# GNN kernel: separate completion semaphores for the two broadcast loads of the sort, and position look-ups begun in the mask phase, ahead of layer 0

A Trainium2 kernel in raw Bass, reviewed for correctness before it was run.

## The reference

~~~python
import numpy as np
import jax
import jax.numpy as jnp
def _softmax(x, axis=-1):
    return jax.nn.softmax(x, axis=axis)
def _gelu(x):
    return jax.nn.gelu(x, approximate=True)
def _silu(x):
    return jax.nn.silu(x)
def _sigmoid(x):
    return jax.nn.sigmoid(x)
def _layernorm(x, axis=-1, eps=1e-05):
    m = jnp.mean(x, axis=axis, keepdims=True)
    v = jnp.var(x, axis=axis, keepdims=True)
    return (x - m) / jnp.sqrt(v + eps)
def _scatter_add(tgt, idx, src, axis=0):
    return tgt.at[idx].add(src)
def _segment_sum(src, seg, n):
    return jax.ops.segment_sum(src, seg, n)
kernel_name = 'mk_gnn_resnorm_d1_gnn_r64_4ea468'
def setup_inputs(seed: int=0):
    np.random.seed(seed)
    _w = jnp.asarray
    def _rec_inputs():
        import jax
        import jax.numpy as jnp
        _gk = jax.random.key(seed)
        x = -8.776e-05 + 1 * jax.random.normal(jax.random.fold_in(_gk, 1), (100000, 256), jnp.float32)
        src = jax.random.randint(jax.random.fold_in(_gk, 2), (25000,), 0, 100000, jnp.int32)
        dst = jax.random.randint(jax.random.fold_in(_gk, 3), (25000,), 0, 100000, jnp.int32)
        _o = jnp.argsort(dst, stable=True)
        src = src[_o]
        dst = dst[_o]
        return (x, src, dst)
    x, src, dst = _rec_inputs()
    def _L0_gnn_setup():
        import jax, jax.numpy as jnp
        import numpy as np
        N_NODES = 20000
        N_EDGES = 5000
        D = 256
        N_LAYERS = 3
        BN_EPS = 1e-05
        key = jax.random.key(seed)
        ks = jax.random.split(key, 5)
        x = jax.random.normal(ks[0], (N_NODES, D), dtype=jnp.float32)
        src = jax.random.randint(ks[1], (N_EDGES,), 0, N_NODES)
        dst = jax.random.randint(ks[2], (N_EDGES,), 0, N_NODES)
        scale = 1.0 / np.sqrt(D)
        thetas = jax.random.normal(ks[3], (N_LAYERS, D, D), dtype=jnp.float32) * scale
        phis = jax.random.normal(ks[4], (N_LAYERS, D, D), dtype=jnp.float32) * scale
        gammas = jnp.ones((N_LAYERS, D), dtype=jnp.float32)
        betas = jnp.zeros((N_LAYERS, D), dtype=jnp.float32)
        return {'x': x, 'src': src, 'dst': dst, 'thetas': thetas, 'phis': phis, 'gammas': gammas, 'betas': betas}
    _L0_gnn_all = _L0_gnn_setup()
    _L0_gnn_in = {k: v for k, v in _L0_gnn_all.items() if k in ('thetas', 'phis', 'gammas', 'betas')}
    del _L0_gnn_all
    return {'x': x, 'src': src, 'dst': dst, 'L0_gnn_thetas': _L0_gnn_in['thetas'], 'L0_gnn_phis': _L0_gnn_in['phis'], 'L0_gnn_gammas': _L0_gnn_in['gammas'], 'L0_gnn_betas': _L0_gnn_in['betas']}
def reference(x, src, dst, L0_gnn_thetas, L0_gnn_phis, L0_gnn_gammas, L0_gnn_betas):
    import jax
    import jax.numpy as jnp
    def _L0_gnn_ref(x, src, dst, thetas, phis, gammas, betas):
        import jax, jax.numpy as jnp
        import numpy as np
        N_NODES = 20000
        N_EDGES = 5000
        D = 256
        N_LAYERS = 3
        BN_EPS = 1e-05
        N = x.shape[0]
        for l in range(thetas.shape[0]):
            xi = x[src]
            xj = x[dst]
            e = jax.nn.relu((xj - xi) @ thetas[l].T + xi @ phis[l].T)
            agg = jax.ops.segment_max(e, src, num_segments=N)
            agg = jnp.where(agg < -1e+30, 0.0, agg)
            mu = agg.mean(axis=0)
            var = agg.var(axis=0)
            x = jax.nn.relu((agg - mu) * jax.lax.rsqrt(var + BN_EPS) * gammas[l] + betas[l])
        return x
    x = _layernorm(x + _L0_gnn_ref(x, src, dst, L0_gnn_thetas, L0_gnn_phis, L0_gnn_gammas, L0_gnn_betas), axis=-1)
    return x
_drawn_inputs = setup_inputs
def setup_inputs(seed=0):
    import zlib
    import numpy as np
    out = dict(_drawn_inputs(seed))
    spreads = {'L0_gnn_gammas': (1.0, 0.2), 'L0_gnn_betas': (0.0, 0.1)}
    factors = {}
    for name, (base, spread) in spreads.items():
        noise = np.random.default_rng([zlib.crc32(name.encode()), seed]).standard_normal(out[name].shape)
        drawn = base * np.exp(spread * noise) if base else spread * noise
        out[name] = jnp.asarray(drawn.astype(out[name].dtype))
    for name, factor in factors.items():
        out[name] = (out[name] * factor).astype(out[name].dtype)
    return out
~~~

## The kernel before

This version passed the check below.

Parts that the change does not touch are left out, as marked.

~~~python
import concourse.bass as bass
from concourse import mybir
from contextlib import ExitStack
def loop(engine, count, step, peeled=1):
    head = min(peeled, count - 1)
    for i in range(head):
        step(i, i == 0, False)
    if count - 1 > head:
        with engine.Fori(head, count - 1) as i:
            step(i, False, False)
    step(count - 1, count == 1, True)
class Chain:
    def __init__(self, engine, sem):
        self.engine, self.sem, self.base, self.count, self.per_step = engine, sem, 0, 0, None
    def step(self, i):
        if self.per_step is None and self.count:
            self.per_step = self.count
        self.base = 0 if self.per_step is None else i * self.per_step
        self.count = 0
    def mark(self, instruction):
        self.count += 1
        instruction.then_inc(self.sem, 1)
    def after(self):
        self.engine.wait_ge(self.sem, self.base + self.count)
def gnn_program(nc, x, src, dst, thetas, phis, gammas, betas, out):
    f32, i32 = mybir.dt.float32, mybir.dt.int32
    f16, bf16, f32r = mybir.dt.float16, mybir.dt.bfloat16, mybir.dt.float32r
    ALU = mybir.AluOpType
    ACT = mybir.ActivationFunctionType
    AX_X = mybir.AxisListType.X
    P = 128
    N, D = x.shape
    E = src.shape[0]
    LAYERS = thetas.shape[0]
    KD = D // P
    EPS = 1e-5
    EP = -(-E // 1024) * 1024
    NT = EP // P
    TC = NT // 2
    G = 4
    GE = G * P
    STEPS = EP // (2 * GE)
    NG = 2 * STEPS
    LOW = 512
    LOW_BITS = 9
    HC = -(-(N + 1) // (2 * LOW))
    HIGHS = 2 * HC
    PAD_KEY = N
    ABSENT = EP
    START_PENALTY = -2e38
    END_PENALTY = -1e30
    SKIP = float(1 << 20)
    assert HC <= P and TC <= P and D == KD * P and N < (1 << 20)
    BY_DVE = 2
    R = 6
    BLOCK_ROWS = P * R
    PAIRS = R // 2
    BLOCKS = N // BLOCK_ROWS
    BLOCK_STEPS = BLOCKS // 4
    REST = N - BLOCKS * BLOCK_ROWS
    RR = max((r for r in range(2, R + 1, 2) if REST % r == 0 and REST // r <= P), default=0)
    assert (REST == 0 or RR) and STEPS > 6 and BLOCK_STEPS > STEPS
    src_row = nc.dram_tensor("src_row", (EP,), f32).ap()
    high_row = nc.dram_tensor("high_row", (EP,), f32).ap()
    position_table = nc.dram_tensor("position_table", (HIGHS * LOW, 1), i32).ap()
    sorted_meta = nc.dram_tensor("sorted_meta", (EP, 2), i32).ap()
    sorted_row = nc.dram_tensor("sorted_row", (EP + 2,), f32).ap()
    start_row = nc.dram_tensor("start_row", (EP,), bf16).ap()
    end_row = nc.dram_tensor("end_row", (EP,), bf16).ap()
    agg_rows = [nc.dram_tensor(f"agg_rows{l}", (EP + 1, D), f32).ap() for l in range(LAYERS - 1)]
    agg_cols = [nc.dram_tensor(f"agg_cols{l}", (NG, P, KD * GE), f32).ap() for l in range(LAYERS)]
    done_rows = nc.dram_tensor("done_rows", (EP, D), f32).ap()
    whole = ExitStack()
    with whole:
        def sb(name, shape, dt, ctx=whole):
            return ctx.enter_context(nc.sbuf_tensor(name, shape, dt))
        def pb(name, shape, dt, ctx=whole):
            return ctx.enter_context(nc.psum_tensor(name, shape, dt))
        sort_signals, sorting_done = [], ExitStack()
        def signal(name):
            sort_signals.append(sorting_done.enter_context(nc.semaphore(name)))
# ... lines 82 to 96 left out
        with sorting:
# ... lines 98 to 109 left out
            with ExitStack() as ctx:
# ... lines 111 to 118 left out
                s_raw = whole.enter_context(nc.semaphore("s_raw"))
# ... lines 120 to 124 left out
                s_out = whole.enter_context(nc.semaphore("s_out"))
                s_high = signal("s_high")
                loads = [0]
                with nc.Block() as block:
                    @block.sync
                    def _(sp):
# ... lines 131 to 149 left out
                        sp.wait_ge(s_high, 1)
                        sp.dma_start(high_row.rearrange("(c t p) -> t c p", c=2, p=P), high_f[:, :, :]).then_inc(s_out, 16)
                        sp.wait_ge(s_const, 1)
                        for l in range(LAYERS - 1):
# ... lines 154 to 205 left out
            with ExitStack() as ctx:
# ... lines 207 to 220 left out
                s_stored = whole.enter_context(nc.semaphore("s_stored"))
                with nc.Block() as block:
                    @block.vector
                    def _(dve):
# ... lines 225 to 255 left out
                        chain.after()
                        nc.vector.tensor_scalar(table[:], cnt[:], float(ABSENT), None, ALU.add).then_inc(s_table, 1)
                    @block.tensor
                    def _(pe):
# ... lines 260 to 272 left out
                        nc.tensor.matmul(base_ps[:, 1:2], below[0:HC, 0:HC], incl[:, 1, LOW - 1:LOW], start=True, stop=False)
                        nc.tensor.matmul(base_ps[:, 1:2], ones[0:HC, 0:HC], incl[:, 0, LOW - 1:LOW], start=False, stop=True).then_inc(s_base, 1)
                    @block.sync
                    def _(sp):
                        sp.wait_ge(s_table, 1)
                        sp.dma_start(position_table.rearrange("(c h l) o -> h c (l o)", c=2, l=LOW), table[:]).then_inc(s_stored, 16)
                        sp.wait_ge(s_stored, 16)
            with ExitStack() as ctx:
# ... lines 281 to 291 left out
                pos = sb("pos", [P, 2, G], i32, ctx)
                row = sb("row", [P, 2, G, 2], i32, ctx)
                off_rows = sb("off_rows", [HC, 2, GE], f32, ctx)
                off_low = sb("off_low", [P, G - BY_DVE, LOW], f32, ctx)
                found = [pb(f"found{j}", [P, LOW], f32, ctx) for j in range(G)]
                names = ("hi_ready", "lo_ready", "rows_ready", "hot_ready2", "found_ready", "found_used", "next_ready",
                         "pos_ready", "keys_used", "low_ready", "s_act3")
                (hi_ready, lo_ready, rows_ready, hot_ready, found_ready, found_used, next_ready,
                 pos_ready, keys_used, low_ready, s_act) = [signal(n) for n in names]
                keys_in = [whole.enter_context(nc.semaphore(f"keys_in{b}")) for b in range(2)]
                scattered = [whole.enter_context(nc.semaphore(f"scattered{b}")) for b in range(2)]
                with nc.Block() as block:
                    @block.sync
                    def _(sp):
                        def step(i, first, last):
                            for b in range(2):
                                g = 2 * i + b
                                if not first:
                                    sp.wait_ge(keys_used, g - 1)
                                    sp.wait_ge(rows_ready, g - 1)
                                sp.dma_start(keys[:, b, :], src_row[bass.ds(g * GE, GE)].partition_broadcast(P)).then_inc(keys_in[b], 16)
                                sp.dma_start(highs[:, b, :], high_row[bass.ds(g * GE, GE)].partition_broadcast(HC)).then_inc(keys_in[b], 16)
                        loop(sp, STEPS, step)
                    @block.scalar
                    def _(act):
                        chain = Chain(act, s_act)
                        def hots(g, i, b, start2):
                            act.wait_ge(keys_in[b], 32 * i + 32)
                            for c in range(2):
                                ins = nc.scalar.activation(off_rows[:, c, :], highs[:, b, :], ACT.Square, bias=minus_part[0:HC, c:c + 1])
                            chain.mark(ins)
                            for n in range(G - BY_DVE):
                                ins = nc.scalar.activation(off_low[:, n, :], iota_low[:], ACT.Square, bias=minus_low[:, bass.ds(G * g + BY_DVE + n, 1)])
                            chain.mark(ins)
                            chain.after()
                            if not start2:
                                act.wait_ge(found_ready, G * (g - 1))
                            nc.scalar.activation(hot_rows[:, b, :, :], off_rows[:, :, :], ACT.Relu, bias=ones[0:HC, 0:1], scale=-1.0).then_inc(rows_ready, 1)
                            if not start2:
                                act.wait_ge(next_ready, g)
                                act.wait_ge(found_used, G * (g - 1))
                            nc.scalar.activation(hot_low[:, b, BY_DVE:G, :], off_low[:, :, :], ACT.Relu, bias=ones[:, 0:1], scale=-1.0).then_inc(low_ready, 1)
                            act.wait_ge(rows_ready, g + 1)
                            act.wait_ge(low_ready, g + 1)
                        def step(i, first, last):
                            chain.base, chain.count = 2 + 4 * i, 0
                            for b in range(2):
                                g = 2 * i + b
                                act.wait_ge(next_ready, g + 1)
                                if not first:
                                    act.wait_ge(found_ready, G * (g - 1))
                                for c in range(2):
                                    ins = nc.scalar.copy(c_hi[:, b, c, :], counts[c][:, :])
# ... lines 345 to 350 left out
                    def _(pe):
# ... lines 352 to 355 left out
                        def step(i, first, last):
                            for b in range(2):
# ... lines 358 to 366 left out
                                ins.then_inc(next_ready, 1)
                                pe.wait_ge(rows_ready, g + 1)
                                for j in range(G):
                                    if not (first and b == 0):
# ... lines 371 to 380 left out
                    def _(dve):
# ... lines 382 to 401 left out
                        def step(i, first, last):
                            for b in range(2):
# ... lines 404 to 406 left out
                                    dve.wait_ge(found_ready, G * (g - 1))
                                for c in range(2):
                                    ins = nc.vector.tensor_tensor(c_lo[:, b, c, :], counts[c][:, :], c_hi[:, b, c, :], ALU.subtract)
                                ins.then_inc(lo_ready, 1)
                                if not (first and b == 0):
                                    place(g, 1 - b)
                                if not first:
                                    dve.wait_ge(scattered[b], 64 * i)
                                nc.vector.tensor_copy(row[:, b, :, :], meta[:, bass.ds(G * g, G), :])
                                dve.wait_ge(keys_in[b], 32 * i + 32)
                                for j in range(G):
                                    t = G * g + j
                                    wide = (j + 1) * P
                                    ins = nc.vector.scalar_tensor_tensor(junk[:, j, 0:wide], keys[:, b, 0:wide], src_col[:, bass.ds(t, 1)],
                                                                         earlier[:, GE - wide:GE], ALU.is_equal, ALU.mult,
                                                                         accum_out=same[:, b, j:j + 1])
                                ins.then_inc(keys_used, 1)
                                if not (last and b == 1):
                                    hots(g + 1, 1 - b, first and b == 0)
# ... lines 426 to 429 left out
                    def _(pool):
                        def step(i, first, last):
                            for b in range(2):
                                g = 2 * i + b
                                pool.wait_ge(pos_ready, g + 1)
                                pool.nop(nofuse=True)
                                for j in range(G):
                                    nc.gpsimd.indirect_dma_start(sorted_meta[:, :], bass.IndirectOffsetOnAxis(ap=pos[:, b, j:j + 1], axis=0),
                                                                 row[:, b, j, :], None).then_inc(scattered[b], 16)
                        loop(pool, STEPS, step)
                        for b in range(2):
                            pool.wait_ge(scattered[b], 64 * STEPS)
                            pool.nop(nofuse=True)
        layering = ExitStack()
        mask = sb("mask", [P, EP], bf16, layering)
        with ExitStack() as ctx:
            sm = sb("sm", [TC, 2, P, 2], i32, ctx)
            here = sb("here", [TC, 2, P], f32, ctx)
            prev = sb("prev", [TC, 2, P], f32, ctx)
            nxt = sb("nxt", [TC, 2, P], f32, ctx)
            cols = sb("cols", [TC, 3, 2, P], f32, ctx)
            flag = sb("flag", [TC, 2, P], f32, ctx)
            pen = sb("pen", [TC, 2, 2, P], bf16, ctx)
            edge = sb("edge", [1, 2], f32, ctx)
            tp = [pb(f"tq{s}", [P, NT], f32, ctx) for s in range(3)]
            (here_ready, edge_ready, pens_ready, cols_ready, tp_ready, s_dve) = [
                signal(n) for n in ("here_ready", "edge_ready", "pens_ready", "cols_ready", "tp_ready", "s_dve4")]
            m_in, row_out, shift_in, pens_out, mask_in = [whole.enter_context(nc.semaphore(n))
                                                          for n in ("m_in", "row_out", "shift_in", "pens_out", "mask_in")]
            with nc.Block() as block:
                @block.sync
                def _(sp):
                    sp.dma_start(sm[:].rearrange("t c p m -> t c (p m)"), sorted_meta.rearrange("(c t p) m -> t c (p m)", c=2, p=P)).then_inc(m_in, 16)
                    sp.wait_ge(edge_ready, 1)
                    sp.dma_start(sorted_row[0:1].unsqueeze(0), edge[:, 0:1]).then_inc(row_out, 16)
                    sp.dma_start(sorted_row[EP + 1:EP + 2].unsqueeze(0), edge[:, 1:2]).then_inc(row_out, 16)
                    sp.wait_ge(here_ready, 1)
                    sp.dma_start(sorted_row[1:EP + 1].rearrange("(c t p) -> t c p", c=2, p=P), here[:]).then_inc(row_out, 16)
                    sp.wait_ge(row_out, 48)
                    sp.dma_start(prev[:], sorted_row[0:EP].rearrange("(c t p) -> t c p", c=2, p=P)).then_inc(shift_in, 16)
                    sp.dma_start(nxt[:], sorted_row[2:EP + 2].rearrange("(c t p) -> t c p", c=2, p=P)).then_inc(shift_in, 16)
                    sp.wait_ge(pens_ready, 1)
                    sp.dma_start(start_row.rearrange("(c t p) -> t c p", c=2, p=P), pen[:, 0, :, :]).then_inc(pens_out, 16)
                    sp.dma_start(end_row.rearrange("(c t p) -> t c p", c=2, p=P), pen[:, 1, :, :]).then_inc(pens_out, 16)
                    sp.wait_ge(pens_out, 32)
                    sp.dma_start(mask[:], start_row.partition_broadcast(P)).then_inc(mask_in, 16)
                    sp.wait_ge(mask_in, 16)
                @block.vector
                def _(dve):
                    chain = Chain(dve, s_dve)
                    nc.vector.memset(edge[:, 0:1], -1.0)
                    nc.vector.memset(edge[:, 1:2], float(N + 1)).then_inc(edge_ready, 1)
                    dve.wait_ge(m_in, 16)
                    nc.vector.tensor_copy(here[:], sm[:, :, :, 0]).then_inc(here_ready, 1)
                    nc.vector.tensor_copy(cols[:, 1, :, :], sm[:, :, :, 1])
                    dve.wait_ge(here_ready, 1)
                    nc.vector.tensor_scalar(cols[:, 0, :, :], here[:], float(N - 1), None, ALU.min)
                    dve.wait_ge(shift_in, 32)
                    chain.mark(nc.vector.tensor_tensor(prev[:], here[:], prev[:], ALU.not_equal))
                    chain.mark(nc.vector.tensor_tensor(nxt[:], here[:], nxt[:], ALU.is_equal))
                    chain.after()
                    nc.vector.tensor_scalar(pen[:, 0, :, :], prev[:], START_PENALTY, None, ALU.mult)
                    chain.mark(nc.vector.scalar_tensor_tensor(flag[:], here[:], float(N), nxt[:], ALU.is_ge, ALU.max))
                    chain.after()
                    nc.vector.tensor_scalar(pen[:, 1, :, :], flag[:], END_PENALTY, None, ALU.mult).then_inc(pens_ready, 1)
                    nc.vector.scalar_tensor_tensor(cols[:, 2, :, :], flag[:], SKIP, here[:], ALU.mult, ALU.add).then_inc(cols_ready, 1)
                    dve.wait_ge(tp_ready, 1)
                    for s, to in enumerate((gat_src, gat_dst, put_src)):
                        nc.vector.tensor_copy(to[:], tp[s][:, :])
                @block.tensor
                def _(pe):
                    pe.wait_ge(cols_ready, 1)
                    for s in range(3):
                        for c in range(2):
                            ins = nc.tensor.transpose(tp[s][:, c * TC:(c + 1) * TC], cols[:, s, c, :], ident[0:TC, 0:TC])
                    ins.then_inc(tp_ready, 1)
        with nc.Block() as block:
            @block.gpsimd
            def _(pool):
                for spent in sort_signals:
                    pool.sem_clear(spent)
        sorting_done.close()
        w_in, w_t, w_ev, sd_ready, var_ready = [whole.enter_context(nc.semaphore(n)) for n in
                                                ("w_in", "w_t", "w_ev", "sd_ready", "var_ready")]
        ask_ready, pos_kept, *pos_in = [whole.enter_context(nc.semaphore(n)) for n in ("ask_ready", "pos_kept", "pos_in0", "pos_in1")]
        EARLY = 2
        AHEAD = 3
        for layer in range(LAYERS):
            one = layer == 0
            more = layer < LAYERS - 1
            with ExitStack() as ctx:
                L = str(layer)
                w_raw = sb("w_raw" + L, [P, 2, KD, D], f32, ctx)
                w_full = sb("w_full" + L, [P, 2, KD, D], f32, ctx)
                w_high = sb("w_high" + L, [P, 2, KD, D], f32r, ctx)
                w_low = sb("w_low" + L, [P, 2, KD, D], f32r, ctx)
# ... lines 526 to 545 left out
                signals = [whole.enter_context(nc.semaphore(n + L)) for n in names]
                (idx_ready, j_turned, j_high, j_ready, i_high, i_ready, yz_ready, sum_ready,
                 agg_ready, sq_ready, row_turned, row_ready, s_dve) = signals[:13]
                i_turned, (j_full, i_full) = (signals[13], (None, None)) if one else (None, signals[13:])
                j_in, i_in, pen_in, agg_out, row_out = [[whole.enter_context(nc.semaphore(f"{n}{b}_{L}")) for b in range(2)]
                                                        for n in ("j_in", "i_in", "pen_in", "agg_out", "row_out")]
                with nc.Block() as block:
                    @block.gpsimd
                    def _(pool):
                        def keep(i, b):
                            pool.wait_ge(pos_in[b], 64 * i + 64)
                            nc.gpsimd.tensor_copy(gat_pos[:, bass.ds(G * (2 * i + b), G)], told[:, b, :]).then_inc(pos_kept, 1)
                        def look_up(i, start=False):
                            for b in range(2):
                                g = 2 * i + b
                                if not start:
                                    keep(i - 1, b)
                                nc.gpsimd.tensor_copy(ask[:, b, :], gat_dst[:, bass.ds(G * g, G)]).then_inc(ask_ready, 1)
                                pool.wait_ge(ask_ready, g + 1)
                                if not start:
                                    pool.wait_ge(pos_kept, g - 1)
                                pool.nop(nofuse=True)
                                for j in range(G):
                                    nc.gpsimd.indirect_dma_start(told[:, b, j:j + 1], None, position_table[:, :],
                                                                 bass.IndirectOffsetOnAxis(ap=ask[:, b, j:j + 1], axis=0)).then_inc(pos_in[b], 16)
                        def gather(i, first, last):
                            for b in range(2):
                                g = 2 * i + b
                                if layer == 1:
                                    pool.wait_ge(pos_kept, g + 1)
                                if not first:
                                    pool.wait_ge(j_turned, g - 1)
                                    if one:
                                        pool.wait_ge(i_turned, g - 1)
# ... lines 580 to 588 left out
                                for j in range(G):
                                    nc.gpsimd.indirect_dma_start(fresh[:, b, j, :], None, from_[:, :],
                                                                 bass.IndirectOffsetOnAxis(ap=idx[:, b, 0, j:j + 1], axis=0)).then_inc(j_in[b], 16)
                                if one:
                                    for j in range(G):
                                        nc.gpsimd.indirect_dma_start(own[:, b, j, :], None, x[:, :],
                                                                     bass.IndirectOffsetOnAxis(ap=idx[:, b, 1, j:j + 1], axis=0)).then_inc(i_in[b], 16)
                        if layer == 1:
                            gather(0, True, False)
                            for i in range(EARLY, EARLY + AHEAD):
                                look_up(i)
                            with pool.Fori(1, STEPS - EARLY - AHEAD + 1) as i:
                                gather(i, False, False)
                                look_up(i + EARLY + AHEAD - 1)
                            for b in range(2):
                                keep(STEPS - 1, b)
                            with pool.Fori(STEPS - EARLY - AHEAD + 1, STEPS) as i:
                                gather(i, False, False)
                        else:
                            loop(pool, STEPS, gather)
                        if one and more:
                            for i in range(EARLY):
                                look_up(i, i == 0)
                    @block.sync
                    def _(sp):
                        sp.dma_start(w_raw[:, 0, :, :], thetas[layer].rearrange("(m o) i -> o m i", o=P)).then_inc(w_in, 16)
                        sp.dma_start(w_raw[:, 1, :, :], phis[layer].rearrange("(m o) i -> o m i", o=P)).then_inc(w_in, 16)
                        def load_pen(g, b):
                            sp.dma_start(pen[:, b, :], end_row[bass.ds(g * GE, GE)].unsqueeze(0)).then_inc(pen_in[b], 16)
                        def load_own(g, b):
                            if not one:
                                sp.dma_start(own[:, b, :, :].rearrange("p a d -> p (a d)"),
                                             agg_cols[layer - 1][bass.ds(g, 1), :, :].rearrange("a p f -> p (a f)")).then_inc(i_in[b], 16)
                        for b in range(2):
                            load_own(b, b)
                            load_pen(b, b)
                        def store_rows(g, b):
                            sp.wait_ge(row_ready, g + 1)
                            sp.dma_start(agg_rows[layer][bass.ds(g * GE, GE), :].rearrange("(a p) d -> p a d", p=P), rows[:, b, :, :]).then_inc(row_out[b], 16)
                        def store_cols(g, b):
                            sp.wait_ge(agg_ready, 2 * g + 2)
# ... lines 630 to 649 left out
                        for b in range(2):
                            if more:
                                sp.wait_ge(row_out[b], 16 * STEPS)
                            sp.wait_ge(agg_out[b], 16 * STEPS)
                    @block.tensor
                    def _(pe):
                        pe.wait_ge(w_in, 32 * (layer + 1))
                        for s in range(2):
# ... lines 658 to 662 left out
                            ins.then_inc(w_t, 1)
                        def turn(rows_, b, signal):
                            for j in range(G):
                                for k in range(KD):
                                    ins = nc.tensor.transpose(xt_ps[:, k, j * P:(j + 1) * P], rows_[:, b, j, k * P:(k + 1) * P], ident[:])
                            ins.then_inc(signal, 1)
                        def turn_j(g, i, b, start):
                            pe.wait_ge(j_in[b], 64 * i + 64)
# ... lines 671 to 720 left out
                    @block.scalar
                    def _(act):
                        def columns(g, i, b, start2):
                            act.wait_ge(j_turned, g + 1)
                            if not start2:
                                act.wait_ge(yz_ready, 2 * g - 2)
                            if one:
                                nc.scalar.copy(x_high[:, b, 0, :, :], xt_ps[:, :, :]).then_inc(j_high, 1)
                                act.wait_ge(i_turned, g + 1)
                                nc.scalar.copy(x_high[:, b, 1, :, :], xt_ps[:, :, :]).then_inc(i_high, 1)
                                return
                            for k in range(KD):
                                ins = nc.scalar.activation(x_full[:, b, 0, k, :], xt_ps[:, k, :], ACT.Relu, bias=bn_b[:, k:k + 1], scale=bn_a[:, k:k + 1])
                            ins.then_inc(j_full, 1)
                            act.wait_ge(i_in[b], 16 * i + 16)
                            own_k = own[:, b, :, :].rearrange("p a d -> p (a d)")
                            for k in range(KD):
                                ins = nc.scalar.activation(x_full[:, b, 1, k, :], own_k[:, k * GE:(k + 1) * GE], ACT.Relu, bias=bn_b[:, k:k + 1], scale=bn_a[:, k:k + 1])
                            ins.then_inc(i_full, 1)
                            act.wait_ge(j_full, g + 1)
                            nc.scalar.copy(x_high[:, b, 0, :, :], x_full[:, b, 0, :, :]).then_inc(j_high, 1)
                            act.wait_ge(i_full, g + 1)
                            nc.scalar.copy(x_high[:, b, 1, :, :], x_full[:, b, 1, :, :]).then_inc(i_high, 1)
                        for b in range(2):
                            columns(b, 0, b, True)
                        def step(i, first, last):
                            for b in range(2):
# ... lines 748 to 750 left out
                                for m in range(KD):
                                    act.wait_ge(sum_ready, 2 * g + m + 1)
                                    if not first and m == 0:
                                        if more:
                                            act.wait_ge(row_turned, g - 1)
                                        act.wait_ge(agg_out[b], 16 * i)
                                    nc.scalar.activation(agg[:, b, m, :], summ[:, b, m, :], ACT.Relu,
                                                         accum_out=sums[:, 0, m, bass.ds(g, 1)]).then_inc(agg_ready, 1)
                                    act.wait_ge(agg_ready, 2 * g + m + 1)
                                    nc.scalar.activation(sq[:], agg[:, b, m, :], ACT.Square,
                                                         accum_out=sums[:, 1, m, bass.ds(g, 1)]).then_inc(sq_ready, 1)
                        loop(act, STEPS, step)
                        act.wait_ge(var_ready, layer + 1)
                        nc.scalar.activation(stat[:, 3, :], stat[:, 2, :], ACT.Sqrt).then_inc(sd_ready, 1)
                    @block.vector
                    def _(dve):
# ... lines 767 to 815 left out
                        if more:
                            dve.wait_ge(row_turned, NG)
                            dve.wait_ge(row_out[1], 16 * (STEPS - 1))
                            nc.vector.tensor_copy(rows[:, 1, :, :], row_ps[:, :, :]).then_inc(row_ready, 1)
                        dve.wait_ge(sq_ready, 2 * NG)
                        base_count = chain.base + chain.count
                        n = [base_count]
                        def link(ins):
                            n[0] += 1
                            ins.then_inc(s_dve, 1)
                            dve.wait_ge(s_dve, n[0])
                        for s in range(2):
                            link(nc.vector.tensor_reduce(stat[:, s, :], sums[:, s, :, :], AX_X, ALU.add))
# ... lines 829 to 838 left out
        with ExitStack() as ctx:
# ... lines 840 to 860 left out
            (spread_ready, spread_turned, base_ready, s_dve, added_b, added_f, aggr_b, aggr_f, sd_b, sd_f,
             norm_b, norm_f, y_b, y_f, act_ready, idx_ready) = [whole.enter_context(nc.semaphore(n + "_o")) for n in names]
            x_in, out_done = [[whole.enter_context(nc.semaphore(f"{n}{k}")) for k in range(4)] for n in ("x_in", "out_done")]
            own_in, xs_in, done_out = [[whole.enter_context(nc.semaphore(f"{n}{b}_o")) for b in range(2)]
# ... lines 865 to 867 left out
            tail = [(P, R)] * (BLOCKS - 4 * BLOCK_STEPS) + ([(REST // RR, RR)] if REST else [])
            def stages(engine, step, tail_step, edges_over=lambda: None):
                step(0, True, False, True, True)
                with engine.Fori(1, STEPS - 1) as i:
# ... lines 872 to 880 left out
            with nc.Block() as block:
                @block.sync
                def _(sp):
# ... lines 884 to 889 left out
                    def load_own(g, b):
                        sp.dma_start(own[:, b, :, :].rearrange("p k f -> p (k f)"),
                                     agg_cols[LAYERS - 1][bass.ds(g, 1), :, :].rearrange("a p f -> p (a f)")).then_inc(own_in[b], 16)
                    def store(i, k, np_=P, r_=R):
                        sp.wait_ge(y_b, PAIRS * (4 * i + k + 1))
                        if np_ == P and r_ == R:
                            to = out_blocks[bass.ds(4 * i + k, 1), :, :].rearrange("a p f -> p (a f)")
                        else:
                            to = out[N - REST:N, :].rearrange("(p r) d -> p (r d)", r=RR)
                        sp.dma_start(to, xout[0:np_, k, 0:r_, :].rearrange("p r d -> p (r d)")).then_inc(out_done[k], 16)
                    for b in range(2):
                        load_own(b, b)
                    for k in range(4):
                        load(0, k)
                    def store_group(g, b):
                        sp.wait_ge(y_f, g + 1)
                        sp.dma_start(done_rows[bass.ds(g * GE, GE), :].rearrange("(a p) d -> p a d", p=P), yf[:, b, :, :]).then_inc(done_out[b], 16)
                    def step(i, first, last, edges, ahead):
                        for k in range(4):
# ... lines 909 to 925 left out
                    for b in range(2):
                        sp.wait_ge(done_out[b], 16 * STEPS)
                @block.gpsimd
                def _(pool):
                    def step(i, first, last):
                        for b in range(2):
                            g = 2 * i + b
                            if not first:
                                pool.wait_ge(added_f, g - 1)
                                pool.nop(nofuse=True)
                            nc.gpsimd.tensor_copy(idx[:, b, :], gat_src[:, bass.ds(G * g, G)]).then_inc(idx_ready, 1)
                            pool.wait_ge(idx_ready, g + 1)
                            pool.nop(nofuse=True)
                            for j in range(G):
                                nc.gpsimd.indirect_dma_start(xs[:, b, j, :], None, x[:, :],
                                                             bass.IndirectOffsetOnAxis(ap=idx[:, b, j:j + 1], axis=0)).then_inc(xs_in[b], 16)
                    loop(pool, STEPS, step)
                @block.tensor
# ... lines 944 to 980 left out
                def _(dve):
# ... lines 982 to 1000 left out
                    def factors(kind, n, s, ps, aggr_, sd_, y_, norm_, np_, r_, base):
# ... lines 1002 to 1014 left out
                        chain.after()
                        nc.vector.tensor_scalar(sd[0:np_, s, 0:r_], aggr[0:np_, s, 0:r_, 1], EPS, None, ALU.add).then_inc(aggr_, 1)
                        dve.wait_ge(sd_, n + 1)
                        if base:
# ... lines 1019 to 1027 left out
                    MARKS = 3
# ... lines 1029 to 1039 left out
                @block.scalar
                def _(act):
                    def normalise(kind, n, s, ps, to, aggr_, sd_, norm_, np_, r_, freed):
                        _, _, sd, rstd, shift = work[kind]
# ... lines 1044 to 1076 left out
        with ExitStack() as ctx:
            SLOTS = 2
            yo = sb("yo", [P, SLOTS, G, D], f32, ctx)
            idx = sb("idx_p", [P, SLOTS, G], i32, ctx)
            idx_ready = whole.enter_context(nc.semaphore("idx_ready_p"))
            yo_in, put = [[whole.enter_context(nc.semaphore(f"{n}{b}_p")) for b in range(SLOTS)] for n in ("yo_in", "put")]
# ... lines 1083 to 1113 left out
_INS = ['x', 'src', 'dst', 'L0_gnn_thetas', 'L0_gnn_phis', 'L0_gnn_gammas', 'L0_gnn_betas']
def kernel(**inputs):
# ... lines 1116 to 1121 left out
    for name in _INS:
        a = _np.ascontiguousarray(inputs[name])
        arrays[f"in_{name}_dram"] = a
        args.append(nc.dram_tensor(f"in_{name}_dram", a.shape, _mybir.dt.from_np(a.dtype), kind="ExternalInput").ap())
    args.append(nc.dram_tensor("out_0_dram", inputs['x'].shape, _mybir.dt.float32, kind="ExternalOutput").ap())
# ... lines 1127 to 1130 left out
~~~

## The change

The counting sort loads two broadcast rows per group. Giving `highs` its own semaphore lets ScalarE start its one-hot rows without waiting for VectorE to release `keys`. The destination column of the sorted edges is now transposed on its own as soon as it is read, so GpSimd can start the `position_table` look-ups while the mask is still being built. The look-ups for layer 1 are then split over the mask phase, the end of layer 0 and layer 1 itself, with `LEAD` steps done before the steady loop.

~~~diff
--- before.py
+++ after.py
@@ -297,27 +297,28 @@
                 names = ("hi_ready", "lo_ready", "rows_ready", "hot_ready2", "found_ready", "found_used", "next_ready",
                          "pos_ready", "keys_used", "low_ready", "s_act3")
                 (hi_ready, lo_ready, rows_ready, hot_ready, found_ready, found_used, next_ready,
                  pos_ready, keys_used, low_ready, s_act) = [signal(n) for n in names]
-                keys_in = [whole.enter_context(nc.semaphore(f"keys_in{b}")) for b in range(2)]
+                keys_in, highs_in = [[whole.enter_context(nc.semaphore(f"{n}{b}")) for b in range(2)] for n in ("keys_in", "highs_in")]
                 scattered = [whole.enter_context(nc.semaphore(f"scattered{b}")) for b in range(2)]
                 with nc.Block() as block:
                     @block.sync
                     def _(sp):
                         def step(i, first, last):
                             for b in range(2):
                                 g = 2 * i + b
                                 if not first:
+                                    sp.wait_ge(rows_ready, g - 1)
+                                sp.dma_start(highs[:, b, :], high_row[bass.ds(g * GE, GE)].partition_broadcast(HC)).then_inc(highs_in[b], 16)
+                                if not first:
                                     sp.wait_ge(keys_used, g - 1)
-                                    sp.wait_ge(rows_ready, g - 1)
                                 sp.dma_start(keys[:, b, :], src_row[bass.ds(g * GE, GE)].partition_broadcast(P)).then_inc(keys_in[b], 16)
-                                sp.dma_start(highs[:, b, :], high_row[bass.ds(g * GE, GE)].partition_broadcast(HC)).then_inc(keys_in[b], 16)
                         loop(sp, STEPS, step)
                     @block.scalar
                     def _(act):
                         chain = Chain(act, s_act)
                         def hots(g, i, b, start2):
-                            act.wait_ge(keys_in[b], 32 * i + 32)
+                            act.wait_ge(highs_in[b], 16 * i + 16)
                             for c in range(2):
                                 ins = nc.scalar.activation(off_rows[:, c, :], highs[:, b, :], ACT.Square, bias=minus_part[0:HC, c:c + 1])
                             chain.mark(ins)
                             for n in range(G - BY_DVE):
@@ -412,9 +413,9 @@
                                     place(g, 1 - b)
                                 if not first:
                                     dve.wait_ge(scattered[b], 64 * i)
                                 nc.vector.tensor_copy(row[:, b, :, :], meta[:, bass.ds(G * g, G), :])
-                                dve.wait_ge(keys_in[b], 32 * i + 32)
+                                dve.wait_ge(keys_in[b], 16 * i + 16)
                                 for j in range(G):
                                     t = G * g + j
                                     wide = (j + 1) * P
                                     ins = nc.vector.scalar_tensor_tensor(junk[:, j, 0:wide], keys[:, b, 0:wide], src_col[:, bass.ds(t, 1)],
@@ -439,8 +440,27 @@
                         loop(pool, STEPS, step)
                         for b in range(2):
                             pool.wait_ge(scattered[b], 64 * STEPS)
                             pool.nop(nofuse=True)
+        IN_MASKS, AFTER_LAYER_0, IN_LAYER_1 = [min(n, (STEPS - 2) // 4) for n in (4, 2, 3)]
+        LEAD = IN_MASKS + AFTER_LAYER_0 + IN_LAYER_1
+        ask_ready, pos_kept, *pos_in = [whole.enter_context(nc.semaphore(n)) for n in ("ask_ready", "pos_kept", "pos_in0", "pos_in1")]
+        def keep(i, b):
+            nc.gpsimd.wait_ge(pos_in[b], 64 * i + 64)
+            nc.gpsimd.tensor_copy(gat_pos[:, bass.ds(G * (2 * i + b), G)], told[:, b, :]).then_inc(pos_kept, 1)
+        def look_up(i, start=False):
+            for b in range(2):
+                g = 2 * i + b
+                if not start:
+                    keep(i - 1, b)
+                nc.gpsimd.tensor_copy(ask[:, b, :], gat_dst[:, bass.ds(G * g, G)]).then_inc(ask_ready, 1)
+                nc.gpsimd.wait_ge(ask_ready, g + 1)
+                if not start:
+                    nc.gpsimd.wait_ge(pos_kept, g - 1)
+                nc.gpsimd.nop(nofuse=True)
+                for j in range(G):
+                    nc.gpsimd.indirect_dma_start(told[:, b, j:j + 1], None, position_table[:, :],
+                                                 bass.IndirectOffsetOnAxis(ap=ask[:, b, j:j + 1], axis=0)).then_inc(pos_in[b], 16)
         layering = ExitStack()
         mask = sb("mask", [P, EP], bf16, layering)
         with ExitStack() as ctx:
             sm = sb("sm", [TC, 2, P, 2], i32, ctx)
@@ -451,10 +471,11 @@
             flag = sb("flag", [TC, 2, P], f32, ctx)
             pen = sb("pen", [TC, 2, 2, P], bf16, ctx)
             edge = sb("edge", [1, 2], f32, ctx)
             tp = [pb(f"tq{s}", [P, NT], f32, ctx) for s in range(3)]
-            (here_ready, edge_ready, pens_ready, cols_ready, tp_ready, s_dve) = [
-                signal(n) for n in ("here_ready", "edge_ready", "pens_ready", "cols_ready", "tp_ready", "s_dve4")]
+            (here_ready, edge_ready, pens_ready, cols_ready, tp_ready, s_dve, dst_ready, dst_turned, dst_cols) = [
+                signal(n) for n in ("here_ready", "edge_ready", "pens_ready", "cols_ready", "tp_ready", "s_dve4", "dst_ready", "dst_turned",
+                                    "dst_cols")]
             m_in, row_out, shift_in, pens_out, mask_in = [whole.enter_context(nc.semaphore(n))
                                                           for n in ("m_in", "row_out", "shift_in", "pens_out", "mask_in")]
             with nc.Block() as block:
                 @block.sync
@@ -480,11 +501,13 @@
                     nc.vector.memset(edge[:, 0:1], -1.0)
                     nc.vector.memset(edge[:, 1:2], float(N + 1)).then_inc(edge_ready, 1)
                     dve.wait_ge(m_in, 16)
                     nc.vector.tensor_copy(here[:], sm[:, :, :, 0]).then_inc(here_ready, 1)
-                    nc.vector.tensor_copy(cols[:, 1, :, :], sm[:, :, :, 1])
+                    nc.vector.tensor_copy(cols[:, 1, :, :], sm[:, :, :, 1]).then_inc(dst_ready, 1)
                     dve.wait_ge(here_ready, 1)
                     nc.vector.tensor_scalar(cols[:, 0, :, :], here[:], float(N - 1), None, ALU.min)
+                    dve.wait_ge(dst_turned, 1)
+                    nc.vector.tensor_copy(gat_dst[:], tp[1][:, :]).then_inc(dst_cols, 1)
                     dve.wait_ge(shift_in, 32)
                     chain.mark(nc.vector.tensor_tensor(prev[:], here[:], prev[:], ALU.not_equal))
                     chain.mark(nc.vector.tensor_tensor(nxt[:], here[:], nxt[:], ALU.is_equal))
                     chain.after()
@@ -492,29 +515,35 @@
                     chain.mark(nc.vector.scalar_tensor_tensor(flag[:], here[:], float(N), nxt[:], ALU.is_ge, ALU.max))
                     chain.after()
                     nc.vector.tensor_scalar(pen[:, 1, :, :], flag[:], END_PENALTY, None, ALU.mult).then_inc(pens_ready, 1)
                     nc.vector.scalar_tensor_tensor(cols[:, 2, :, :], flag[:], SKIP, here[:], ALU.mult, ALU.add).then_inc(cols_ready, 1)
-                    dve.wait_ge(tp_ready, 1)
-                    for s, to in enumerate((gat_src, gat_dst, put_src)):
+                    dve.wait_ge(tp_ready, 2)
+                    for s, to in ((0, gat_src), (2, put_src)):
                         nc.vector.tensor_copy(to[:], tp[s][:, :])
                 @block.tensor
                 def _(pe):
-                    pe.wait_ge(cols_ready, 1)
-                    for s in range(3):
+                    def turn(s, signal_):
                         for c in range(2):
                             ins = nc.tensor.transpose(tp[s][:, c * TC:(c + 1) * TC], cols[:, s, c, :], ident[0:TC, 0:TC])
-                    ins.then_inc(tp_ready, 1)
+                        ins.then_inc(signal_, 1)
+                    pe.wait_ge(dst_ready, 1)
+                    turn(1, dst_turned)
+                    pe.wait_ge(cols_ready, 1)
+                    turn(0, tp_ready)
+                    turn(2, tp_ready)
+                @block.gpsimd
+                def _(pool):
+                    pool.wait_ge(dst_cols, 1)
+                    for i in range(IN_MASKS):
+                        look_up(i, i == 0)
         with nc.Block() as block:
             @block.gpsimd
             def _(pool):
                 for spent in sort_signals:
                     pool.sem_clear(spent)
         sorting_done.close()
         w_in, w_t, w_ev, sd_ready, var_ready = [whole.enter_context(nc.semaphore(n)) for n in
                                                 ("w_in", "w_t", "w_ev", "sd_ready", "var_ready")]
-        ask_ready, pos_kept, *pos_in = [whole.enter_context(nc.semaphore(n)) for n in ("ask_ready", "pos_kept", "pos_in0", "pos_in1")]
-        EARLY = 2
-        AHEAD = 3
         for layer in range(LAYERS):
             one = layer == 0
             more = layer < LAYERS - 1
             with ExitStack() as ctx:
@@ -551,24 +580,8 @@
                                                         for n in ("j_in", "i_in", "pen_in", "agg_out", "row_out")]
                 with nc.Block() as block:
                     @block.gpsimd
                     def _(pool):
-                        def keep(i, b):
-                            pool.wait_ge(pos_in[b], 64 * i + 64)
-                            nc.gpsimd.tensor_copy(gat_pos[:, bass.ds(G * (2 * i + b), G)], told[:, b, :]).then_inc(pos_kept, 1)
-                        def look_up(i, start=False):
-                            for b in range(2):
-                                g = 2 * i + b
-                                if not start:
-                                    keep(i - 1, b)
-                                nc.gpsimd.tensor_copy(ask[:, b, :], gat_dst[:, bass.ds(G * g, G)]).then_inc(ask_ready, 1)
-                                pool.wait_ge(ask_ready, g + 1)
-                                if not start:
-                                    pool.wait_ge(pos_kept, g - 1)
-                                pool.nop(nofuse=True)
-                                for j in range(G):
-                                    nc.gpsimd.indirect_dma_start(told[:, b, j:j + 1], None, position_table[:, :],
-                                                                 bass.IndirectOffsetOnAxis(ap=ask[:, b, j:j + 1], axis=0)).then_inc(pos_in[b], 16)
                         def gather(i, first, last):
                             for b in range(2):
                                 g = 2 * i + b
                                 if layer == 1:
@@ -594,22 +607,22 @@
                                         nc.gpsimd.indirect_dma_start(own[:, b, j, :], None, x[:, :],
                                                                      bass.IndirectOffsetOnAxis(ap=idx[:, b, 1, j:j + 1], axis=0)).then_inc(i_in[b], 16)
                         if layer == 1:
                             gather(0, True, False)
-                            for i in range(EARLY, EARLY + AHEAD):
+                            for i in range(LEAD - IN_LAYER_1, LEAD):
                                 look_up(i)
-                            with pool.Fori(1, STEPS - EARLY - AHEAD + 1) as i:
+                            with pool.Fori(1, STEPS - LEAD + 1) as i:
                                 gather(i, False, False)
-                                look_up(i + EARLY + AHEAD - 1)
+                                look_up(i + LEAD - 1)
                             for b in range(2):
                                 keep(STEPS - 1, b)
-                            with pool.Fori(STEPS - EARLY - AHEAD + 1, STEPS) as i:
+                            with pool.Fori(STEPS - LEAD + 1, STEPS) as i:
                                 gather(i, False, False)
                         else:
                             loop(pool, STEPS, gather)
                         if one and more:
-                            for i in range(EARLY):
-                                look_up(i, i == 0)
+                            for i in range(IN_MASKS, LEAD - IN_LAYER_1):
+                                look_up(i)
                     @block.sync
                     def _(sp):
                         sp.dma_start(w_raw[:, 0, :, :], thetas[layer].rearrange("(m o) i -> o m i", o=P)).then_inc(w_in, 16)
                         sp.dma_start(w_raw[:, 1, :, :], phis[layer].rearrange("(m o) i -> o m i", o=P)).then_inc(w_in, 16)
~~~

## The check

The check is the build for the chip, then a run in the instruction-level simulator with its race detector on. The run must end, and the outputs must be finite and agree with the reference within bounds. The ways it can end:

A. it passes
B. a data race: two accesses to the same memory (SBUF, PSUM or DRAM) that nothing orders, a PSUM bank conflict among them
C. a semaphore race: a wait that different increments can meet, or an increment or clear that is not ordered with a wait and can change what the wait sees
D. deadlock or hang: instructions wait on each other for ever, whether the build finds the cycle, the simulator stops, or the run times out
E. NaN or inf turns up in an output or on the way
F. wrong values: finite, but they differ from the reference by more than the check allows
G. a read of memory that was never written or still holds another tile's data, or an access out of bounds
H. the build refuses the kernel: no space, an operand or instruction that the hardware rules do not allow, or a check of the builder such as low-precision accumulation
I. the chip stops the program with an error

## The review, before the run

Sizes: E = 25000 gives EP = 25600, NT = 200, TC = 100, STEPS = 25. `(STEPS - 2) // 4` is 5, so the three parts are 4, 2 and 3, and LEAD = 9.

**Split load semaphores.** Each `highs_in[b]` and each `keys_in[b]` now gets 16 per trip, and both waits became `16 * i + 16`.
- `highs[:, b]` is reloaded after `sp.wait_ge(rows_ready, g - 1)`. The Relu that raises `rows_ready` follows `chain.after()` on the Square that reads `highs`, so group g-2 has finished reading.
- That group also waited on `highs_in[b]` first, so one load per semaphore is in flight.
- `keys` keeps `keys_used` at g-1, with the same argument.
- SP waits for nothing it did not wait for before, so no new cycle appears.

**Lost transitive order.** The `highs` load no longer implies `keys_used >= g - 1`, so ScalarE may run further ahead of VectorE.
- `hot_rows` is guarded by `found_ready`.
- `hot_low` is guarded by `next_ready` at g and `found_used` at G*(g-1), which is later than anything `keys_used` implied.
- `c_hi` is guarded by `found_ready` of group g-2, whose matmuls should need the VectorE result computed from `c_hi`.
- A `keys_in` wait in unseen VectorE lines would be a hazard. The shown wait sits directly before the only visible use of `keys`.

**Early transpose.** `dst_ready` rides on the write of `cols[:, 1]`. PE turns plane 1, VectorE waits for `dst_turned`, copies `tp[1]` to `gat_dst` and raises `dst_cols`, for which Pool waits. VectorE raises `dst_ready` before it waits for `dst_turned`, so there is no cycle.
- Bank safety: PE starts `turn(0, tp_ready)` only after `cols_ready`, which VectorE raises after its read of `tp[1]`.
- VectorE reads `tp[0]` and `tp[2]` only at `tp_ready` 2, when PE has finished. This holds even if these tensors share a bank.
- `cols[:, 0]` and `cols[:, 2]` precede `cols_ready` in VectorE order, as before.
- All 200 columns of `tp[1]` are written before the copy.

**Look-up tally.** The mask phase does steps 0–3, layer 0's end 4–5, and layer 1's start 6–8. `Fori(1, 17)` does `look_up(i + 8)`, steps 9–24; then `keep(24, b)`.
- Each step occurs once, and only step 0 has `start` true.
- Gathers cover 0, 1–16 and 17–24.
- At `gather(0)` ten groups are kept and one or two are needed. At `gather(i)` 2(i+7) are kept against 2i+2. The last loop runs after all 50.

**Reuse of `ask` and `told`.** `keep(i - 1, b)` waits for `pos_in[b]` at 64i, so the four DMAs of the earlier step have finished with both buffers. `pos_kept` at g-1 is exactly that copy, and it is awaited before the next DMA writes `told`. `ask_ready` at g+1 covers the index copy.

**Across blocks.** `keep` has yet to wait for the DMAs of step 3 when the mask block ends. Their target and semaphores must outlive it. `ask_ready`, `pos_kept` and `pos_in` are in `whole` and are not in `sort_signals`. `told`, `ask` and `gat_pos` already lived from layer 0 to layer 1, and no shown line from the sort's end to the layer loop allocates them, so they should come from the earlier `whole` set.
- `position_table` is complete: SP waits for `s_stored` in an earlier block.
- The three new sort signals are cleared after the mask block has closed.

**Build.** No new SBUF or PSUM. Two more lasting semaphores come on top of roughly 130, under the 256 on the core, of which some are reserved. `nc.gpsimd.wait_ge` inside `pool.Fori` emits to the same engine as the other `nc.gpsimd` calls there. `highs` and `keys` shapes are unchanged, and the arithmetic is untouched.

Least trusted place: the sort's ScalarE running further ahead behind `highs_in`, since part of its partners' code is not shown. Every visible reuse has its own explicit guard.

A 0.90, B 0.02, C 0.02, D 0.02, E 0.005, F 0.01, G 0.005, H 0.015, I 0.005

Forecast: A

## The result

The version passed the check.

## Why

The run passed. No run with a part left out is shown, so the reasons below come from the code, and every slip named is "not run".

**Split load semaphores.** Each of `highs_in[b]` and `keys_in[b]` has one load per trip, so `16 * i + 16` is the full count on both. A second `highs` load into slot `b` must pass `sp.wait_ge(rows_ready, g - 1)`. The Relu behind `rows_ready` follows `chain.after()` on the Square that reads `highs`, and that Square waited for the previous load. For `keys` the same holds through `keys_used`, which rides on the last VectorE read of the slot. Only one load per semaphore is therefore ever outstanding, and no other increment can meet the wait. Had VectorE kept `32 * i + 32`, it would wait in group 0 for 32 while `keys_in[0]` stood at 16. The next load that could raise it is for group 2, later in SP's order, behind `sp.wait_ge(keys_used, g - 1)`, which needs group 0 finished. VectorE and SP would wait on each other for ever.

**ScalarE with less to hold it back.** `off_rows` and `off_low` have one copy each. They are protected by `act.wait_ge(rows_ready, g + 1)` and `act.wait_ge(low_ready, g + 1)` at the end of `hots`. The `hot_rows` and `hot_low` slots have their own waits on `found_ready`, `next_ready` and `found_used`. None of these leaned on `keys_used`.

**Early transpose.** `dst_ready` rides on the copy into `cols[:, 1]`, `dst_turned` on the last transpose of plane 1, and `dst_cols` on the copy into `gat_dst`, for which Pool waits. A `tp` tensor takes 800 bytes per partition, and the order here does not rest on which bank it lies in. PE resumes only at `cols_ready`, which VectorE raises after its read of `tp[1]`, and VectorE reads the rest only at `dve.wait_ge(tp_ready, 2)`. A wait for 1 would have let it read `tp[2]` while PE wrote it.

**Look-up schedule.** With 25 steps, LEAD is 4 + 2 + 3 = 9. Steps 0–3, 4–5 and 6–8 come first, then `look_up(i + LEAD - 1)` for i = 1 to 16 gives 9–24, and `keep(STEPS - 1, b)` closes. Had the loops kept the old lead of 5 in their bounds, i would reach 20 and step 28 would be asked for. Its first column, 4 * 56 = 224, is past the 200 columns of `tp[1]`, from which `gat_dst` is copied.

**Reuse of `ask` and `told`.** `look_up(i)` calls `keep(i - 1, b)` first. That waits for 64 * i, so the earlier four DMAs have finished reading `ask` and writing `told`. `nc.gpsimd.wait_ge(pos_kept, g - 1)` is exactly the count after that copy. `ask_ready` at g + 1 orders the index copy before the DMAs that read it.

**DMAs across blocks.** Step 3's look-ups are waited for by `keep` only after the mask block ends. `pos_in` and `pos_kept` are in `whole` and not in `sort_signals`, so `pool.sem_clear(spent)` never touches them. Created through `signal(...)`, they would have been cleared, each with a total that later waits build on.

**Not settled.** The allocations of `told`, `ask` and `gat_pos` and parts of VectorE's and PE's sort code are left out above. For those the pass shows only that nothing went wrong in this run. It also says nothing of whether the change saves time.

## On a chip

The pass was in the simulator, and no chip run is shown. The Trainium skill's SBUF page says that VectorE in a two-port mode keeps GpSimd from writing DMA descriptors; look-ups now run beside VectorE's mask work, so on a chip they may be delayed, which should cost time and not correctness because `keep` waits for the full completion count before it reads `told`. How much of the intended overlap remains is not run.

## The review in hindsight

The forecast was right. The deciding steps were the tally of look-up steps against LEAD and the check that "`ask_ready`, `pos_kept` and `pos_in` are in `whole` and are not in `sort_signals`". Those were the places where moving code between blocks could have lost a step or cleared a live count.

The review was also right to list what the shared semaphore used to imply ("The `highs` load no longer implies `keys_used >= g - 1`") and to look for an explicit guard on each buffer.

One item is missing from that list. The review asked about an unseen `keys_in` wait on VectorE, but not about an unseen VectorE read of `highs`. Such a read would have lost its order against the next `highs` load into its slot, which no longer waits for `keys_used` at g - 1. The clean pass found no such race.

## What to carry to other kernels

When one semaphore shared by two loads is split, recompute every wait threshold on it, and then list what the old joint wait ordered by accident: each buffer needs a guard that does not rest on that joint wait. The Trainium skill's DMA page says that two loads from one queue need not complete in issue order, so the second load's count need not stand for the first.

When work is moved to an earlier block, write out which steps run in each block with real numbers, and check that semaphores, sources, index buffers and targets of DMAs left in flight outlive the block and any clear that follows.
